# A change to a kernel

A Trainium2 kernel in raw Bass. Each change is traced through the code before it is run; then its result is given, and at the end why.

## The inputs

From the reference program:

~~~python
kernel_name = 'mk_adaln_ffn_d2_seqx_r4_6e709a'
~~~

The reference program's inputs, by name, type and shape:

~~~text
x: float32 [4, 512, 512]
fside_BxSxS_0: float32 [4, 512, 512]
cond_512: float32 [4, 128]
L0_cond_w: float32 [512]
L0_cond_u: float32 [512]
L0_ffn_router_w: float32 [512, 8]
L0_ffn_gate_w: float32 [8, 512, 512]
L0_ffn_up_w: float32 [8, 512, 512]
L0_ffn_down_w: float32 [8, 512, 512]
L0_ffn_shared_gate_w: float32 [512, 512]
L0_ffn_shared_up_w: float32 [512, 512]
L0_ffn_shared_down_w: float32 [512, 512]
L1_cond_w: float32 [512]
L1_cond_u: float32 [512]
L1_ffn_w1: float32 [2048, 512]
L1_ffn_w2: float32 [512, 2048]
~~~

## The kernel

This version passes the check below. Parts that the changes do not touch are left out, as marked.

~~~python
from contextlib import ExitStack
import concourse.bass as bass
from concourse import mybir
F32 = mybir.dt.float32
BF16 = mybir.dt.bfloat16
I32 = mybir.dt.int32
U32 = mybir.dt.uint32
ALU = mybir.AluOpType
ACT = mybir.ActivationFunctionType
AX = mybir.AxisListType
P = 128
EXP30 = 10686474581524.463
MAGIC = 12582912.0
EPS = 1e-5
class Steps:
    def __init__(self, eng, sem):
        self.eng, self.sem, self.base, self.n = eng, sem, 0, 0
    def mark(self, ins):
        self.n += 1
        ins.then_inc(self.sem, 1)
    def settle(self):
        self.eng.wait_ge(self.sem, self.base + self.n)
# ... lines 23 to 28 left out
def build(nc, x, fside, cond, w0, u0, router_w, gate_w, up_w, down_w, sh_gate, sh_up, sh_down,
          w1c, u1c, w1, w2, out, slot_rows, slot_out):
    B, T, C = x.shape
    TD = cond.shape[1]
    E = router_w.shape[1]
    F = gate_w.shape[2]
    FF = w1.shape[0]
    KC = C // P
    KF = F // P
    KG = FF // P
    TQ = T // P
    NT = B * TQ
    NCH = B * KC
    NS = NT + E - 1
    STEPS_A = 26
    NU = 2 * NT
    WE = 3 * KC * F
# ... lines 46 to 48 left out
    out_v = out.rearrange("b (q p) c -> (b q) p c", p=P)
    rows_v = slot_rows.rearrange("(s p) c -> s p c", p=P)
    moe_v = slot_out.rearrange("(s p) c -> s p c", p=P)
    w1_v = w1.rearrange("(g p) c -> g p c", p=P)
    w2_v = w2.rearrange("(r p) f -> r p f", p=P)
    def ytok_tiles(z):
        b, c = (z - 6) // 4, (z - 6) % 4
# ... lines 56 to 65 stand in the diff
        def sem(name):
            return ctx.enter_context(nc.semaphore(name))
        resid = sb("resid", [P, NT * C])
        ytok = sb("ytok", [P, NT * C])
        r1tok = ytok
        region = sb("region", [P, 2 * KC * T * 2])
        y0T = region[:, 0:2 * KC * T].rearrange("p (a k t) -> p a k t", a=2, k=KC)
# ... lines 73 to 75 left out
        w1T = w1flat.rearrange("p (k f) -> p k f", k=KC)
        w2T = w2flat.rearrange("p (g c) -> p g c", g=KG)
        wexp = sb("wexp", [P, 2 * WE])
        wsh = wexp[:, WE:2 * WE].rearrange("p (m k f) -> p m k f", m=3, k=KC)
        fk = sb("fk", [P, 2, TQ, P])
        xk = sb("xk", [P, 2, TQ, P])
        ksb = sb("ksb", [P, 2, T])
        kk = sb("kk", [P, 2, 2, T])
        ekv = sb("ekv", [P, 2, T])
        bwd_n = sb("bwd_n", [P, T + 1])
        bwd_d = sb("bwd_d", [P, T + 1])
# ... lines 87 to 98 stand in the diff
        gt1 = work[:, 3, :]
# ... lines 100 to 105 stand in the diff
        heT = sb("heT", [P, KF, P])
        oE = xk[:, :, :, :].rearrange("p a q t -> p a (q t)")
        ident = sb("ident", [P, P])
        identb = sb("identb", [P, P], BF16)
        ones = sb("ones", [P, P])
        upper = work[:, 8, 0:P]
        iota_e = sb("iota_e", [P, E])
# ... lines 113 to 116 left out
        cnd = den[:, 0, :].rearrange("p (b t) -> p b t", b=B)
        tf = sb("tf", [P, B])
        dhalf = sb("dhalf", [P, B])
        osh = sb("osh", [P, B])
        ew = sb("ew", [P, 2, KC])
        dec = sb("dec", [P, 2, KC, B])
# ... lines 123 to 134 left out
        magic = sb("magic", [P, 1])
        posn = sb("posn", [P, 2], U32)
        wq = sb("wq", [P, 2, 8])
        sc = sb("sc", [P, 2, 16])
        rsc = sb("rsc", [P, NT])
        bank = [ctx.enter_context(nc.psum_tensor(f"bank{i}", [P, 512], F32)) for i in range(8)]
        KPS, XPS, GPS, UPS, DPS, YPS, LPS, MPS = bank
# ... lines 142 to 148 left out
        s_resid = sem("s_resid")
        s_zero = sem("s_zero")
        s_ktr = sem("s_ktr")
        s_xtr = sem("s_xtr")
# ... lines 153 to 159 left out
        s_y = sem("s_y")
# ... lines 161 to 175 left out
        s_res = sem("s_res")
# ... lines 177 to 187 left out
        s_rms = sem("s_rms")
# ... lines 189 to 193 left out
        s_eu = sem("s_eu")
        s_et = sem("s_et")
        s_eh = sem("s_eh")
        s_ehtr = sem("s_ehtr")
        s_ehT = sem("s_ehT")
        s_eo = sem("s_eo")
# ... lines 200 to 205 stand in the diff
        s_mo = [sem(f"s_mo{j}") for j in range(4)]
        s_x1 = sem("s_x1")
        s_t1 = sem("s_t1")
        s_q1 = sem("s_q1")
        s_q1tr = sem("s_q1tr")
        s_q1T = sem("s_q1T")
# ... lines 212 to 233 left out
        q1 = late(11, 1).bitcast(BF16).rearrange("p (a c) -> p a c", a=2)
        q1T = late(12, 1).bitcast(BF16).rearrange("p (a k t) -> p a k t", a=2, k=KC)
        q2 = late(13, 2).bitcast(BF16)
        q2T = late(15, 2).bitcast(BF16).rearrange("p (g t) -> p g t", g=KG)
        fin = late(17, 2).rearrange("p (a c) -> p a c", a=2)
        HPS = bank[0:4]
# ... lines 240 to 246 stand in the diff
                st.settle()
            t_e = [P, NT, E]
            f = lambda k: rt[:, k, :].rearrange("p (t e) -> p t e", e=E)
            dve.wait_ge(s_lg, B)
            v_.tensor_reduce(score[:], lg[:, :, :], AX.X, ALU.max).then_inc(s_score, 1)
            dve.wait_ge(s_score, 1)
            st.mark(v_.tensor_tensor(out=f(0), in0=lg[:, :, :], in1=score[:].unsqueeze(2).to_broadcast(t_e),
                                     op=ALU.is_equal))
            st.settle()
            one(v_.tensor_tensor(out=f(1), in0=f(0), in1=iota_e[:].unsqueeze(1).to_broadcast(t_e),
                                 op=ALU.mult))
# ... lines 258 to 261 left out
        def route_2(dve, st, v_):
            def one(ins):
                st.mark(ins)
                st.settle()
# ... lines 266 to 270 left out
            one(v_.tensor_copy(g(0), MPS[:, 256:384].rearrange("p (t e) -> p e t", e=E)))
            one(v_.tensor_tensor_scan(rt[:, 1, :], ones[:], rt[:, 0, :], 0.0, ALU.mult, ALU.add))
            one(v_.tensor_tensor(out=rt[:, 2, :], in0=rt[:, 1, :], in1=rt[:, 0, :], op=ALU.subtract))
            one(v_.tensor_reduce(r(0), g(0), AX.X, ALU.add))
            one(v_.tensor_tensor(out=g(3), in0=r(0).unsqueeze(2).to_broadcast(e_t),
                                 in1=iota_j[:].unsqueeze(1).to_broadcast(e_t), op=ALU.is_gt))
            one(v_.tensor_reduce(r(1), g(3), AX.X, ALU.add))
            one(v_.tensor_tensor_scan(r(2), ones[:, 0:E], r(1), 0.0, ALU.mult, ALU.add))
            one(v_.tensor_tensor(out=r(3), in0=r(2), in1=r(1), op=ALU.subtract))
            one(v_.scalar_tensor_tensor(out=r(4), in0=r(3), scalar=float(P), in1=g(2)[:, :, 0],
                                        op0=ALU.mult, op1=ALU.subtract))
            one(v_.tensor_tensor(out=g(4), in0=g(2), in1=r(4).unsqueeze(2).to_broadcast(e_t), op=ALU.add))
            one(v_.tensor_tensor(out=f(1), in0=rt[:, 4, :].rearrange("p (e t) -> p t e", e=E),
                                 in1=MPS[:, 128:256].rearrange("p (t e) -> p t e", e=E), op=ALU.add))
            one(v_.tensor_tensor(out=f(3), in0=f(1), in1=f(5), op=ALU.mult))
# ... lines 286 to 291 left out
            one(v_.tensor_tensor(out=cmp3[:, 1, :, 0:E - 1], in0=cmp3[:, 0, :, 0:E - 1],
                                 in1=sign_e[0:1, 0:E - 1].unsqueeze(1).to_broadcast([1, 24, E - 1]),
                                 op=ALU.mult))
            one(v_.tensor_reduce(tabf[:, 0:2, 0:24], cmp3[:, :, :, 0:E - 1], AX.X, ALU.add))
            st.mark(v_.tensor_scalar(tabi[:, 0, 0:24], tabf[:, 0, 0:24], 48.0, 48.0, ALU.mult, ALU.add))
            st.mark(v_.tensor_scalar(tabi[:, 1, 0:24], tabf[:, 1, 0:24], float(WE), None, ALU.mult))
            st.mark(v_.tensor_scalar(tabi[:, 2, 0:E], rs[0:1, 2, 0:E], 1.0, None, ALU.add))
            st.settle()
# ... lines 300 to 302 left out
        def _(sp):
            sp.dma_start(fk[:, 0], f_v[0, :, :, 0:P]).then_inc(s_f[0], 16)
            sp.dma_start(xk[:, 0], x_v[0, :, :, 0:P]).then_inc(s_x[0], 16)
            with nc.allow_non_contiguous_dma(reason="vectors of 512 channels"):
                for j, v in enumerate((w0, u0, w1c, u1c)):
                    sp.dma_start(par[:, j, :], v.rearrange("(k p) -> p k", p=P)).then_inc(s_par, 16)
                sp.dma_start(cnd, cond.unsqueeze(0).to_broadcast([P, B, TD])).then_inc(s_par, 16)
                sp.dma_start(rw[:, :, :], router_w.rearrange("(k p) e -> p k e", p=P)).then_inc(s_par, 16)
            for n in range(NCH):
                if n + 1 < NCH:
                    m = n + 1
                    b, c = m // KC, m % KC
                    if m >= 2:
                        sp.wait_ge(s_ktr, m - 1)
                        sp.wait_ge(s_xtr, m - 1)
                    sp.dma_start(fk[:, m % 2], f_v[b, :, :, c * P:(c + 1) * P]).then_inc(s_f[m % 2], 16)
                    sp.dma_start(xk[:, m % 2], x_v[b, :, :, c * P:(c + 1) * P]).then_inc(s_x[m % 2], 16)
                for j, src in enumerate((w1_v[n], w2_v[n // 4, :, (n % 4) * 512:(n % 4 + 1) * 512])):
                    if n >= 1:
                        sp.wait_ge(s_stat, 2 * (n - 1) + j + 1)
                    sp.dma_start(wstat_in[:, j], src).then_inc(s_ws[j], 16)
                if n == 0:
                    for j, src in enumerate((sh_gate, sh_up, sh_down)):
                        sp.dma_start(wsh[:, j], src.rearrange("(k p) f -> p k f", p=P)).then_inc(s_wsh, 16)
                if n == 2:
                    for b in range(B):
                        sp.dma_start(resid[:, b * TQ * C:(b + 1) * TQ * C].rearrange("p (q c) -> p q c", q=TQ),
                                     x_v[b]).then_inc(s_resid, 16)
                if n == 3:
                    sp.wait_ge(s_const, N_CONST)
                if n >= 3 and n < 3 + 12:
                    for s in range(2 * (n - 3), 2 * (n - 3) + 2):
                        sp.dma_start(rows_v[s], zero).then_inc(s_zero, 16)
            for e in range(E):
                dst = wexp[:, (e % 2) * WE:(e % 2 + 1) * WE].rearrange("p (m k f) -> p m k f", m=3, k=KC)
                if e == 1:
                    for m in (NCH, NCH + 1):
# ... lines 340 to 350 stand in the diff
                if e >= 2:
                    tiles = sp.value_load(tabi[0:1, 2, e - 2:e - 1], min_val=1, max_val=NS + 1)
                    sp.wait_ge(s_eo, tiles)
                for j, src in enumerate((gate_w, up_w, down_w)):
                    sp.dma_start(dst[:, j], src[e].rearrange("(k p) f -> p k f", p=P)).then_inc(s_wl, 16)
                sp.wait_ge(s_wl, 48 * (e + 1))
            with sp.Fori(0, NT // 2) as i:
                for a in range(2):
                    sp.wait_ge(s_fin, i * 2 + (a + 2))
                    sp.dma_start(out_v[bass.ds(i * 2 + a, 1)].rearrange("o p c -> (o p) c"),
                                 fin[:, a]).then_inc(s_store[a], 16)
            for a in range(2):
                sp.wait_ge(s_store[a], 16 * (NT // 2 + 1))
        @block.gpsimd
        def _(pool):
# ... lines 366 to 375 left out
            g.affine_select(out=upper, in_=ones[:], compare_op=ALU.is_gt, fill=0.0, base=0,
# ... lines 377 to 385 left out
            g.memset(magic[:], MAGIC).then_inc(s_const, 1)
            pool.wait_ge(s_const, 6)
            g.tensor_copy(identb[:], ident[:]).then_inc(s_const, 1)
            def products(n, p):
                pool.wait_ge(s_kexp, n + 1)
                g.tensor_tensor(out=ekv[:, p], in0=kk[:, p, 0], in1=ksb[:, p], op=ALU.mult).then_inc(s_pre, 1)
                pool.wait_ge(s_pre, n + 1)
                st.mark(g.tensor_tensor(out=ksb[:, p], in0=kk[:, p, 1], in1=ksb[:, p], op=ALU.mult))
            def sums(n, p):
                pool.wait_ge(s_comb, n + 1)
                st.settle()
                st.mark(g.tensor_tensor(out=den[:, p], in0=den[:, p], in1=kk[:, p, 1], op=ALU.add))
                st.settle()
                g.tensor_tensor(out=num[:, p], in0=num[:, p], in1=ksb[:, p], op=ALU.add).then_inc(s_nd, 1)
            for z in range(STEPS_A):
# ... lines 401 to 404 left out
                if z == 19:
                    pool.wait_ge(s_zero, 16 * (NS + 1))
                    pool.wait_ge(s_pos, 1)
                    for t in range(NT):
                        pool.wait_ge(s_scaled, t + 1)
                        g.indirect_dma_start(slot_rows[:, :],
                                             bass.IndirectOffsetOnAxis(ap=pos[:, t:t + 1], axis=0),
                                             ytok[:, t * C:(t + 1) * C], None).then_inc(s_scat, 16)
                if z >= 10:
                    m = z - 10
                    pool.wait_ge(s_dn, m + 1)
                    pool.wait_ge(s_resid, 16 * B)
                    g.tensor_tensor(out=resid[:, m * C:(m + 1) * C], in0=resid[:, m * C:(m + 1) * C],
                                    in1=dn_sb, op=ALU.add).then_inc(s_res, 1)
# ... lines 419 to 429 left out
            for a in range(2):
                pool.wait_ge(s_ost[a], 16 * ((NS + 1 - a) // 2 + 1))
            for t in range(NT + 4):
                if t < NT:
                    g.indirect_dma_start(resid[:, t * C:(t + 1) * C], None, slot_out[:, :],
                                         bass.IndirectOffsetOnAxis(ap=pos[:, t:t + 1], axis=0),
# ... lines 436 to 439 left out
                if t >= 4:
# ... lines 441 to 443 left out
                    st.mark(g.tensor_tensor(out=t1[:, m % 2], in0=t1[:, m % 2], in1=r, op=ALU.mult))
                    st.settle()
                    g.tensor_tensor(out=r, in0=r, in1=t1[:, m % 2], op=ALU.add).then_inc(s_y1, 1)
        @block.scalar
        def _(act):
            st = Steps(act, s_astep)
            a_ = nc.scalar.activation
            act.wait_ge(s_par, 96)
            act.wait_ge(s_tf, 1)
            a_(tf[:], dhalf[:], ACT.Sigmoid).then_inc(s_tf, 1)
            for l in range(2):
                st.mark(a_(ew[:, l], par[:, 2 * l], ACT.Exp))
            st.settle()
            a_(ew[:, :, :], ew[:, :, :], ACT.Exp, scale=-1.0).then_inc(s_tf, 1)
            def k_copy(n, p):
                act.wait_ge(s_ktr, n + 1)
                if not isinstance(n, int) or n >= 2:
                    act.wait_ge(s_nd, n - 1)
                a_(ksb[:, p], KPS[:, :], ACT.Copy).then_inc(s_kcopy, 1)
            def k_exp(n, p):
                act.wait_ge(s_ukc, n + 1)
                a_(kk[:, p], kk[:, p], ACT.Exp).then_inc(s_kexp, 1)
            def r_out(n, b, c):
                act.wait_ge(s_rtr, n - (NCH - 1))
                act.wait_ge(s_scat, 16 * NT)
                a_(r1tok[:, bass.ds(b * (TQ * C), TQ * C)].rearrange("p (q c) -> p q c", q=TQ)
                   [:, :, c * P:(c + 1) * P], YPS[:, :].rearrange("p (q c) -> p q c", q=TQ),
                   ACT.Copy).then_inc(s_rev, 1)
            def x_tanh(n):
                act.wait_ge(s_xtr, n + 1)
# ... lines 474 to 479 stand in the diff
                    act.wait_ge(s_g, k + 1)
                    if k:
                        act.wait_ge(s_gt, k)
                    a_(gtanh, GPS[:, :], ACT.Tanh, scale=0.5).then_inc(s_tanh, 1)
                if z < NCH:
                    k_copy(z, z % 2)
                if z >= 10:
                    m = z - 10
                    act.wait_ge(s_down, m + 1)
                    if m:
                        act.wait_ge(s_res, m)
                    a_(dn_sb, DPS[:, :], ACT.Copy).then_inc(s_dn, 1)
                if z < NCH:
                    k_exp(z, z % 2)
                if 6 <= z < 22 and z % 4 == 2:
# ... lines 495 to 497 left out
                    a_(lgT, LPS[0:E, :], ACT.Copy).then_inc(s_lgT, 1)
                for q in ytok_tiles(z) if 6 <= z < 22 else ():
                    act.wait_ge(s_ytr, q + 1)
                    a_(ytok[:, q * C:(q + 1) * C], YPS[:, :], ACT.Copy).then_inc(s_ytok, 1)
                if z < NCH:
                    n = z
                    for j in range(2):
# ... lines 505 to 507 left out
                        a_(junk, wstat_in[:, j], ACT.Square,
                           accum_out=wstat[:, j, n:n + 1]).then_inc(s_stat, 1)
                    x_tanh(n)
                if z == 18:
                    act.wait_ge(s_oh, 1)
                    a_(score[:], score[:], ACT.Sigmoid).then_inc(s_score, 1)
                    act.wait_ge(s_score, 2)
                    act.wait_ge(s_ytok, NT)
                    for t in range(NT):
                        a_(ytok[:, t * C:(t + 1) * C], ytok[:, t * C:(t + 1) * C], ACT.Copy,
                           scale=score[:, t:t + 1]).then_inc(s_scaled, 1)
# ... lines 519 to 524 stand in the diff
                              ).then_inc(s_xe[p], 16)
            def xe_copy(s, p):
                act.wait_ge(s_xetr, s + 3)
                act.wait_ge(s_eu, s + 1)
                a_(xeT[:, p].rearrange("p k t -> p (k t)"), XPS[:, :], ACT.Copy).then_inc(s_xeT, 1)
            def e_tanh(s):
                act.wait_ge(s_eg, s + 1)
                act.wait_ge(s_gt, s + NT)
                a_(gtanh, GPS[:, :], ACT.Tanh, scale=0.5).then_inc(s_et, 1)
            def he_copy(s):
                act.wait_ge(s_ehtr, s + 2)
                act.wait_ge(s_eo, s + 1)
                a_(heT.rearrange("p k t -> p (k t)"), LPS[:, :], ACT.Copy).then_inc(s_ehT, 1)
            def o_copy(s, p, k):
                act.wait_ge(s_eo, s + 2)
                act.wait_ge(s_ost[p], k * 16 + 16)
                a_(oE[:, p], DPS[:, :], ACT.Copy).then_inc(s_oe, 1)
                act.wait_ge(s_oe, s + 2)
                act.dma_start(moe_v[bass.ds(s, 1)].rearrange("o p c -> (o p) c"), oE[:, p]
# ... lines 544 to 551 left out
            for p in range(2):
                xe_copy(p, p)
            e_tanh(0)
            def e_step(s, p, k, chunk=None, ratio=None, fetch=True, last=False, units=()):
                if chunk:
                    n, b, c = chunk
                    if not isinstance(n, int) or n >= NCH + 2:
# ... lines 559 to 570 stand in the diff
                    r_out(*ratio)
                he_copy(s)
                if chunk:
# ... lines 574 to 598 stand in the diff
                if not isinstance(t, int) or t >= 2:
                    act.wait_ge(s_y1, t - 1)
                a_(t1[:, a], resid[:, bass.ds(t * C, C)], ACT.Tanh, scale=0.5).then_inc(s_t1, 1)
            def q1T_copy(t, a):
                act.wait_ge(s_q1tr, t + 2)
                act.wait_ge(s_hh, t * 4 + 4)
                a_(q1T[:, a].rearrange("p k t -> p (k t)"), QPS[:, 0:512], ACT.Copy).then_inc(s_q1T, 1)
            def gelu(t, a, j):
                act.wait_ge(s_q2, t * 2 + 1)
                act.wait_ge(s_hh, t * 4 + (j + 9))
                a_(gel[:, a, j * 512:(j + 1) * 512], HPS[j][:, :], ACT.Gelu,
                   scale=sc[:, a, 4:5]).then_inc(s_gelu, 1)
            def scale_2(t, a):
                act.wait_ge(s_amax, t + 1)
                for h in range(2):
                    a_(gel[:, a, h * 1024:(h + 1) * 1024], gel[:, a, h * 1024:(h + 1) * 1024], ACT.Identity,
                       scale=sc[:, a, 6:7], bias=magic[:, 0:1]).then_inc(s_rnd, 1)
            def q2T_half(t):
                act.wait_ge(s_q2tr, t + 2)
                act.wait_ge(s_out, t + 1)
                a_(q2T[:, 0:8].rearrange("p g t -> p (g t)"), TPS[0], ACT.Copy).then_inc(s_q2Ta, 1)
            def step_1(t, a):
                at = lambda m: not isinstance(t, int) or 0 <= t + m < NT
# ... lines 622 to 644 left out
        def _(pe):
# ... lines 646 to 652 left out
            def four(out, src, idt, done):
                for q in range(4):
                    last = tr(out[:, q * P:(q + 1) * P], src(q), idt)
                last.then_inc(done, 1)
            def k_tr(n, p, count):
                pe.wait_ge(s_f[p], count)
                if not isinstance(n, int) or n >= 1:
                    pe.wait_ge(s_kcopy, n)
                four(KPS, lambda q: fk[:, p, q, :], ident[:], s_ktr)
            def r_tr(n, p):
                pe.wait_ge(s_y, n + 1)
                if not isinstance(n, int):
                    pe.wait_ge(s_rev, n - NCH)
# ... lines 666 to 676 stand in the diff
                if shared:
                    yb = y0T[:, b % 2]
                    if c == 0:
                        pe.wait_ge(s_y, 4 * (b + 1))
                        pe.wait_ge(s_par, 96)
                        if b:
                            pe.wait_ge(s_lgT, b)
                        for k in range(KC):
                            last = mm(LPS[0:E, :], rw[:, k, :], yb[:, k, :], start=k == 0, stop=k == KC - 1)
                        last.then_inc(s_lgmm, 1)
# ... lines 687 to 689 left out
                    for k in range(KC):
                        last = mm(GPS[:, :], wsh[:, 0, k, c * P:(c + 1) * P], yb[:, k, :],
                                  start=k == 0, stop=k == KC - 1)
                    last.then_inc(s_g, 1)
                if z < NCH:
                    k_tr(z, z % 2, 16 * (z // 2 + 1))
                if z >= 10:
# ... lines 697 to 700 left out
                    for j in range(KF):
                        last = mm(DPS[:, :], shT[:, m // 4 % 2, j, m % 4 * P:(m % 4 + 1) * P], wsh[:, 2, j, :],
                                  start=j == 0, stop=j == KF - 1)
                    last.then_inc(s_down, 1)
                if z < NCH:
# ... lines 706 to 708 left out
                    four(XPS, lambda q: xk[:, z % 2, q, :], ident[:], s_xtr)
                if shared:
                    if z > 6:
                        pe.wait_ge(s_h, z - 6)
                    for k in range(KC):
                        last = mm(UPS[:, :], wsh[:, 1, k, c * P:(c + 1) * P], yb[:, k, :],
                                  start=k == 0, stop=k == KC - 1)
                    last.then_inc(s_u, 1)
                    if c == 0:
# ... lines 718 to 720 left out
                        for q in range(4):
                            last = tr(MPS[:, q * E:(q + 1) * E], lgT[:, q * P:(q + 1) * P], ident[0:E, 0:E])
                        last.then_inc(s_lgtr, 1)
                    for t in ytok_tiles(z):
                        if t:
                            pe.wait_ge(s_ytok, t)
                        four(YPS, lambda k: yb[:, k, t % 4 * P:(t % 4 + 1) * P], ident[:], s_ytr)
                if z == 18:
                    pe.wait_ge(s_oh, 1)
                    mm(MPS[:, 128:256], upper, rt[:, 5, :], start=True, stop=True)
                    mm(MPS[:, 256:384], ones[:], rt[:, 5, :], start=True, stop=True).then_inc(s_cum, 1)
                if z == 19:
                    pe.wait_ge(s_wsum, 1)
                    mm(MPS[:, 384:386], ones[:], wsum[:], start=True, stop=True).then_inc(s_wtot, 1)
                for u in units_in_a(z):
                    w_tr(u)
            def e_in(s, p, k):
                pe.wait_ge(s_xe[p], k * 16 + 16)
                if not isinstance(s, int) or s >= 1:
                    pe.wait_ge(s_xeT, s)
                four(XPS, lambda q: xe[:, p, q * P:(q + 1) * P], ident[:], s_xetr)
            def e_weights(s):
                return pe.value_load(tabi[0:1, 1, bass.ds(s, 1)], min_val=0, max_val=WE)
            def e_product(m_, ps, done, at, p):
                for k in range(KC):
                    last = mm(ps[:, :], xeT[:, p, k, :], wexp[:, bass.ds(at + (m_ * KC + k) * F, F)],
                              start=k == 0, stop=k == KC - 1)
                last.then_inc(done, 1)
            def e_gate(s, p):
                loads = pe.value_load(tabi[0:1, 0, bass.ds(s, 1)], min_val=48, max_val=48 * E)
                at = e_weights(s)
                pe.wait_ge(s_wl, loads)
# ... lines 753 to 759 left out
            def e_h(s, p):
                pe.wait_ge(s_eh, s + 2)
                pe.wait_ge(s_ehT, s + 1)
                four(LPS, lambda q: hE[p][:, q * P:(q + 1) * P], ident[:], s_ehtr)
            def e_down(s):
# ... lines 765 to 767 left out
                for j in range(KF):
                    last = mm(DPS[:, :], heT[:, j, :], wexp[:, bass.ds(at + (2 * KC + j) * F, F)],
                              start=j == 0, stop=j == KF - 1)
                last.then_inc(s_eo, 1)
# ... lines 772 to 776 left out
            pe.wait_ge(s_wT, 8)
            def e_step(s, p, k, chunk=None, ratio=None, fetch=True, last=False, units=()):
                if not last:
                    e_gate(s + 1, 1 - p)
                if ratio is not None:
                    r_tr(*ratio)
                e_h(s, p)
                if chunk:
# ... lines 785 to 809 stand in the diff
                four(QPS, lambda q: q1[:, a, q * P:(q + 1) * P], identb[:], s_q1tr)
            def hidden(t, a, j):
                pe.wait_ge(s_q1T, t + 2)
                pe.wait_ge(s_gelu, t * 4 + (j + 1))
                for k in range(KC):
                    last = mm(HPS[j][:, :], q1T[:, a, k, :], w1T[:, k, j * 512:(j + 1) * 512],
                              start=k == 0, stop=k == KC - 1)
                last.then_inc(s_hh, 1)
            def q2_tr(t):
# ... lines 819 to 821 left out
                for g in range(KG):
                    last = tr(TPS[g // 8][:, g % 8 * P:(g % 8 + 1) * P], q2[:, g * P:(g + 1) * P], identb[:])
                last.then_inc(s_q2tr, 1)
            def result(t):
# ... lines 826 to 828 left out
                for g in range(KG):
                    last = mm(OPS[:, :], q2T[:, g, :], w2T[:, g, :], start=g == 0, stop=g == KG - 1)
                last.then_inc(s_out, 1)
            pe.wait_ge(s_wT, NU)
            def step_1(t, a):
                at = lambda m: not isinstance(t, int) or 0 <= t + m < NT
# ... lines 835 to 852 left out
        def _(dve):
# ... lines 854 to 862 left out
            st.mark(v_.tensor_scalar(dhalf[:], tf[:], 0.5, 0.5, ALU.mult, ALU.add))
            st.mark(v_.tensor_scalar(osh[:], tf[:], 0.1, 0.4, ALU.mult, ALU.add))
            st.settle()
            for l in range(2):
                for c in range(KC):
                    st.mark(v_.tensor_scalar(dec[:, l, c, :], dhalf[:], ew[:, l, c:c + 1], None, ALU.mult))
            st.settle()
            dve.wait_ge(s_const, N_CONST)
            def guards(n, p, l, c):
                dve.wait_ge(s_kcopy, n + 1)
                st.mark(v_.tensor_scalar(kk[:, p, 0], ksb[:, p], 30.0, None, ALU.min))
                v_.tensor_scalar(kk[:, p, 1], ksb[:, p], par[:, 2 * l + 1, c:c + 1], 30.0,
                                 ALU.add, ALU.min).then_inc(s_ukc, 1)
            def scans(n, p, l, c, b):
                dve.wait_ge(s_pre, n + 1)
                if not isinstance(n, int) or n >= 1:
                    dve.wait_ge(s_comb, n)
                if not isinstance(n, int) or n >= 2:
                    dve.wait_ge(s_y, n - 1)
                if not isinstance(n, int) or n >= NCH + 2:
                    dve.wait_ge(s_rtr, n - (NCH + 1))
                d1 = dec[:, l, c, bass.ds(b, 1)]
                d = d1.to_broadcast([P, T])
                for sums_, bwd, src in ((den, bwd_d, kk[:, p, 0]), (num, bwd_n, ekv[:, p])):
                    st.mark(v_.tensor_tensor_scan(sums_[:, p], d, src, 0.0, ALU.mult, ALU.add))
                    st.mark(v_.tensor_tensor_scan(bwd[:, 0:T][:, ::-1], d, src[:, ::-1], 0.0,
                                                  ALU.mult, ALU.add))
                st.settle()
                st.mark(v_.scalar_tensor_tensor(out=den[:, p], in0=bwd_d[:, 1:T + 1], scalar=d1,
                                                in1=den[:, p], op0=ALU.mult, op1=ALU.add))
                st.settle()
                v_.scalar_tensor_tensor(out=num[:, p], in0=bwd_n[:, 1:T + 1], scalar=d1,
                                        in1=num[:, p], op0=ALU.mult, op1=ALU.add).then_inc(s_comb, 1)
            def ratio(n, p, l, b):
                dve.wait_ge(s_nd, n + 1)
                st.mark(v_.tensor_scalar(den[:, p], den[:, p], 1e-8, None, ALU.max))
                st.settle()
                st.mark(v_.reciprocal(den[:, p], den[:, p]))
                st.settle()
                o = osh[:, bass.ds(b, 1)]
                ins = v_.scalar_tensor_tensor(out=num[:, p], in0=num[:, p], scalar=o, in1=den[:, p],
                                              op0=ALU.mult, op1=ALU.mult)
                if l:
                    ins.then_inc(s_y, 1)
                    return
                st.mark(ins)
                st.settle()
                dve.wait_ge(s_tx, n + 1)
                if b >= 2:
# ... lines 912 to 937 stand in the diff
                    dve.wait_ge(h_done, before)
                v_.scalar_tensor_tensor(out=gt1, in0=gtanh, scalar=1.0, in1=GPS[:, :],
                                        op0=ALU.add, op1=ALU.mult).then_inc(s_gt, 1)
# ... lines 941 to 946 stand in the diff
                    guards(z, z % 2, 0, z % KC)
                if 6 <= z < 22:
                    b, c = (z - 6) // 4, (z - 6) % 4
                    dve.wait_ge(s_gt, z - 5)
                    dve.wait_ge(s_u, z - 5)
                    if b >= 2:
                        dve.wait_ge(s_down, 4 * (b - 1))
                    v_.scalar_tensor_tensor(out=shT[:, b % 2, c, :], in0=gt1, scalar=0.5, in1=UPS[:, :],
                                            op0=ALU.mult, op1=ALU.mult).then_inc(s_h, 1)
                    if c == 0:
# ... lines 957 to 964 stand in the diff
                if z == 18:
                    v_.tensor_reduce(wsum[:], wstat[:, :, :], AX.X, ALU.add).then_inc(s_wsum, 1)
                if z == 19:
                    dve.wait_ge(s_wtot, 1)
                    v_.tensor_scalar(wq[:, :, 0:1], MPS[:, 384:386].rearrange("p (j o) -> p j o", o=1),
                                     1.0 / (FF * C), EPS, ALU.mult, ALU.max).then_inc(s_sq, 1)
                if z == 21:
                    w = lambda k: wq[:, :, k:k + 1]
                    def one(ins):
                        st.mark(ins)
                        st.settle()
                    dve.wait_ge(s_sq, 2)
                    one(v_.reciprocal(w(2), w(1)))
                    one(v_.tensor_tensor(out=w(3), in0=w(2), in1=w(2), op=ALU.mult))
                    one(v_.tensor_tensor(out=w(3), in0=w(3), in1=w(0), op=ALU.mult))
                    one(v_.tensor_scalar(w(3), w(3), -0.5, 1.5, ALU.mult, ALU.add))
# ... lines 981 to 991 stand in the diff
                if not isinstance(s, int) or s >= 1:
                    dve.wait_ge(s_ehtr, s)
                v_.scalar_tensor_tensor(out=hE[p], in0=gt1, scalar=0.5, in1=UPS[:, :],
                                        op0=ALU.mult, op1=ALU.mult).then_inc(s_eh, 1)
# ... lines 996 to 1035 stand in the diff
            S = lambda a, j: sc[:, a, j:j + 1]
            def round_1(t, a):
                y = r1tok[:, bass.ds(t * C, C)]
                dve.wait_ge(s_y1, t + 1)
                small(v_.tensor_reduce(S(a, 0), y, AX.X, ALU.max, apply_absolute_value=True))
                small(v_.tensor_scalar(S(a, 0), S(a, 0), EPS, 1.0 / 127.0, ALU.max, ALU.mult))
                small(v_.reciprocal(S(a, 1), S(a, 0)))
                dve.wait_ge(s_gelu, t * 4)
                st.mark(v_.tensor_scalar(S(a, 4), S(a, 0), wq[:, 0, 5:6], None, ALU.mult))
                small(v_.tensor_scalar(y1, y, S(a, 1), MAGIC, ALU.mult, ALU.add))
                if not isinstance(t, int) or t >= 2:
                    dve.wait_ge(s_q1tr, t)
                v_.tensor_scalar(q1[:, a], y1, MAGIC, 127.0, ALU.subtract, ALU.min).then_inc(s_q1, 1)
            def largest(t, a):
                for h in range(2):
                    dve.wait_ge(s_gelu, t * 4 + (2 * h + 6))
                    st.mark(v_.tensor_reduce(S(a, 8 + h), gel[:, a, h * 1024:(h + 1) * 1024], AX.X, ALU.max,
                                             apply_absolute_value=True))
                st.settle()
                small(v_.tensor_tensor(out=S(a, 5), in0=S(a, 8), in1=S(a, 9), op=ALU.max))
                small(v_.tensor_scalar(S(a, 5), S(a, 5), EPS, 1.0 / 127.0, ALU.max, ALU.mult))
                st.mark(v_.tensor_scalar(rsc[:, bass.ds(t, 1)], S(a, 5), wq[:, 1, 5:6], None, ALU.mult))
                v_.reciprocal(S(a, 6), S(a, 5)).then_inc(s_amax, 1)
            def round_2(t, a):
                for h in range(2):
                    dve.wait_ge(s_rnd, t * 2 + (h + 1))
                    dve.wait_ge(s_q2tr, t + 1)
                    v_.tensor_scalar(q2[:, h * 1024:(h + 1) * 1024], gel[:, a, h * 1024:(h + 1) * 1024],
                                     MAGIC, 127.0, ALU.subtract, ALU.min).then_inc(s_q2, 1)
            def finish(t, a, k):
                dve.wait_ge(s_out, t + 2)
                dve.wait_ge(s_store[a], k * 16 + 16)
                v_.scalar_tensor_tensor(out=fin[:, a], in0=OPS[:, :], scalar=rsc[:, bass.ds(t, 1)],
                                        in1=resid[:, bass.ds(t * C, C)], op0=ALU.mult, op1=ALU.add
# ... lines 1070 to 1074 left out
            dve.wait_ge(s_eo, NS + 1)
            def step_1(t, a, k=None):
                at = lambda m: not isinstance(t, int) or 0 <= t + m < NT
# ... lines 1078 to 1121 left out
~~~

## The check

Each version is built for the chip and then run in the instruction-level simulator with its race detector on. The run must end, and the outputs must be finite and agree with the reference within bounds. A version can fail by a data race, a semaphore race, a deadlock, NaN or inf, wrong values, a read of memory that it has not written, or a refusal by the build. The simulator fills memory that was never written with NaN and refuses most reads of bytes that still belong to an earlier tile.

## Change 1, to the kernel above

~~~diff
--- before.py
+++ after.py
@@ -56,10 +56,20 @@
         if b == B - 1:
             return range(4 * b, 4 * b + 4) if c == 0 else ()
         return [4 * b + q for q in ((), (0,), (1, 2), (3,))[c]]
+    def w1_unit(u, v):
+        return (u, u % 2, 16 * (u // 2 + 1), 0, v, 0)
+    def w2_unit(i, c):
+        if c < 0:
+            i, c = i - 1, c + 4
+        return (i * 4 + (NU // 4 + c), c % 2, i * 32 + 16 * (NU // 8 + c // 2 + 1), 1, i, c)
     def units_in_a(z):
-        return range(2 * (z - 22), 2 * (z - 22) + 2) if z >= 22 else ()
-    def units_at(s):
-        return range(8 + 4 * (s - NT), 12 + 4 * (s - NT)) if NT <= s < NT + 6 else ()
+        return [w1_unit(u, u) for u in (2 * (z - 22), 2 * (z - 22) + 1)] if z >= 22 else []
+    def units_late(s):
+        k = 2 * (s - NT)
+        return [w1_unit(3 * NU // 4 + k + h, NU // 4 + k + h) for h in range(2)] if s < NT + 4 else []
+    def unit_rows(unit):
+        u, a, loads, j, r, c = unit
+        return w2_v[bass.ds(r, 1), :, c * 512:(c + 1) * 512].rearrange("o p f -> (o p) f") if j else w1_v[r]
     with ExitStack() as ctx:
         def sb(name, shape, dt=F32):
             return ctx.enter_context(nc.sbuf_tensor(name, shape, dt))
@@ -87,12 +97,7 @@
         num = sb("num", [P, 2, T])
         den = sb("den", [P, 2, T])
         tx = sb("tx", [P, 2, T])
-        wraw_a = xk[:, :, :, :].rearrange("p a q t -> p a (q t)")
-        wraw_e = fk[:, :, :, :].rearrange("p a q t -> p a (q t)")
-        txflat = tx[:, :, :].rearrange("p a t -> p (a t)").bitcast(BF16)
-        above = txflat[:, 0:512]
-        below = txflat[:, 512:1024]
-        wtern = txflat[:, 1024:2048].rearrange("p (a t) -> p a t", a=2)
+        wraw = tx
         work = sb("work", [P, 9, 512])
         wstat_in = work[:, 0:2, :]
         gtanh = work[:, 2, :]
@@ -100,6 +105,8 @@
         junk = work[:, 4, :]
         dn_sb = work[:, 5, :]
         zero = work[:, 6, :]
+        wtern_a = xk[:, 0, :, :].rearrange("p q t -> p (q t)").bitcast(BF16)
+        wtern_b = dn_sb.bitcast(BF16)
         xe = work[:, 0:2, :]
         xeT = work[:, 7:9, :].rearrange("p a (k t) -> p a k t", k=KC)
         hE = [junk, zero]
@@ -200,6 +207,7 @@
         s_oe = sem("s_oe")
         s_ost = [sem("s_ost0"), sem("s_ost1")]
         s_wr = [sem("s_wr0"), sem("s_wr1")]
+        s_wrnd = sem("s_wrnd")
         s_tern = sem("s_tern")
         s_wtr = sem("s_wtr")
         s_wT = sem("s_wT")
@@ -240,7 +248,13 @@
         QPS = bank[4][:, :].bitcast(BF16)
         TPS = [bank[5][:, :].bitcast(BF16), bank[6][:, :].bitcast(BF16)]
         OPS = bank[7]
-        WPS = [KPS[:, :].bitcast(BF16), MPS[:, :].bitcast(BF16)]
+        def unit_tern(unit):
+            u, a = unit[0:2]
+            return (wtern_a if isinstance(u, int) and u < NU // 4 else wtern_b)[:, a * 512:(a + 1) * 512]
+        def unit_bank(unit):
+            u, a = unit[0:2]
+            free = isinstance(u, int) and not NU // 4 <= u < 3 * NU // 4
+            return (KPS if free and a == 0 else MPS)[:, 0:256].bitcast(BF16)
         def route_1(dve, st, v_):
             def one(ins):
                 st.mark(ins)
@@ -340,11 +354,11 @@
                         sp.wait_ge(s_ktr, m - 1)
                         sp.dma_start(fk[:, m % 2], f_v[0, :, :, m % KC * P:(m % KC + 1) * P]
                                      ).then_inc(s_f[m % 2], 16)
-                    sp.wait_ge(s_xtr, NCH)
+                    sp.wait_ge(s_y, NCH)
                     for u in range(8):
                         if u >= 2:
                             sp.wait_ge(s_tern, u - 1)
-                        sp.dma_start(wraw_a[:, u % 2], w1_v[u]).then_inc(s_wr[u % 2], 16)
+                        sp.dma_start(wraw[:, u % 2], w1_v[u]).then_inc(s_wr[u % 2], 16)
                     sp.wait_ge(s_down, NT)
                 if e == 2:
                     sp.wait_ge(s_tab, 1)
@@ -474,6 +488,16 @@
                 if n >= 2:
                     act.wait_ge(s_y, n - 1)
                 a_(tx[:, n % 2], XPS[:, :], ACT.Tanh, scale=0.5).then_inc(s_tx, 1)
+            def unit_round(unit):
+                u, a, loads, j = unit[0:4]
+                act.wait_ge(s_rms, 1)
+                act.wait_ge(s_wr[a], loads)
+                a_(wraw[:, a], wraw[:, a], ACT.Identity, scale=wq[:, j, 4:5], bias=magic[:, 0:1]
+                   ).then_inc(s_wrnd, 1)
+            def unit_load(unit):
+                u, a = unit[0:2]
+                act.wait_ge(s_tern, u - 1)
+                act.dma_start(wraw[:, a], unit_rows(unit)).then_inc(s_wr[a], 16)
             for z in range(STEPS_A):
                 if 6 <= z < 22:
                     k = z - 6
@@ -519,6 +543,8 @@
                 if z == 20:
                     act.wait_ge(s_sq, 1)
                     a_(wq[:, :, 1:2], wq[:, :, 0:1], ACT.Sqrt).then_inc(s_sq, 1)
+                for unit in units_in_a(z):
+                    unit_round(unit)
             def xe_load(s, p):
                 act.wait_ge(s_xetr, s + 1)
                 act.dma_start(xe[:, p], rows_v[bass.ds(s, 1)].rearrange("o p c -> (o p) c")
@@ -559,12 +585,12 @@
                         act.wait_ge(s_ktr, n - 1)
                         act.dma_start(fk[:, p], f_v[bass.ds(b, 1), :, :, c * P:(c + 1) * P
                                                     ].rearrange("o p q c -> (o p) q c")).then_inc(s_f[p], 16)
+                for unit in units:
+                    unit_load(unit)
                 if fetch:
                     xe_load(s + 2, p)
                 if k is not None:
                     o_copy(s - 1, 1 - p, k)
-                for u in units[0:2]:
-                    unit_load(u)
                 if not last:
                     e_tanh(s + 1)
                 if ratio:
@@ -574,25 +600,23 @@
                     k_copy(n, p)
                 if fetch:
                     xe_copy(s + 2, p)
-                for u in units[2:4]:
-                    unit_load(u)
+                for unit in units:
+                    unit_round(unit)
                 if chunk:
                     k_exp(n, p)
-            def unit_load(u):
-                act.wait_ge(s_tern, u - 1)
-                src = w1_v[u] if u < NT else w2_v[(u - NT) // 4, :, (u - NT) % 4 * 512:((u - NT) % 4 + 1) * 512]
-                act.dma_start(wraw_e[:, u % 2], src).then_inc(s_wr[u % 2], 16)
             for s in range(4):
-                e_step(s, s % 2, (s - 1) // 2 if s else None, (NCH + s, 0, s), (NCH, 0, 0) if s == 3 else None)
+                e_step(s, s % 2, (s - 1) // 2 if s else None, (NCH + s, 0, s), (NCH, 0, 0) if s == 3 else None,
+                       units=[w2_unit(0, s)])
             with act.Fori(1, 4) as i:
                 for c in range(KC):
                     e_step(i * KC + c, c % 2, i * 2 + ((c + 1) // 2 - 1), (i * KC + (NCH + c), i, c),
-                           (i * KC + (NCH + c - 3), i + (c + 1) // KC - 1, (c + 1) % KC))
+                           (i * KC + (NCH + c - 3), i + (c + 1) // KC - 1, (c + 1) % KC),
+                           units=[w2_unit(i, c)])
             act.wait_ge(s_ktr, 2 * NCH)
             for s in range(NT, NS):
                 n = NCH + s - 3
                 e_step(s, s % 2, (s - 1) // 2, None, (n, B - 1, n % KC) if n < 2 * NCH else None,
-                       s + 2 < NS, s == NS - 1, units_at(s))
+                       s + 2 < NS, s == NS - 1, units_late(s))
             o_copy(NS - 1, (NS - 1) % 2, (NS - 1) // 2)
             def tanh_1(t, a):
                 act.wait_ge(s_x1, t + 1)
@@ -666,11 +690,12 @@
                 elif n > NCH:
                     pe.wait_ge(s_rev, n - NCH)
                 four(YPS, lambda q: num[:, p, q * P:(q + 1) * P], ident[:], s_rtr)
-            def w_tr(u):
+            def w_tr(unit):
+                u = unit[0]
                 pe.wait_ge(s_tern, u + 1)
-                if u >= 2:
-                    pe.wait_ge(s_wT, u - 1)
-                four(WPS[u % 2], lambda q: wtern[:, u % 2, q * P:(q + 1) * P], identb[:], s_wtr)
+                if not isinstance(u, int) or u >= 2:
+                    pe.wait_ge(s_wT, u - 1 if isinstance(u, int) and not NU // 4 <= u <= 3 * NU // 4 else u)
+                four(unit_bank(unit), lambda q: unit_tern(unit)[:, q * P:(q + 1) * P], identb[:], s_wtr)
             for z in range(STEPS_A):
                 b, c = (z - 6) // 4, (z - 6) % 4
                 shared = 6 <= z < 22
@@ -785,25 +810,23 @@
                     k_tr(*chunk)
                 if fetch:
                     e_in(s + 2, p, k + 1)
-                for u in units[0:2]:
-                    w_tr(u)
+                for unit in units:
+                    w_tr(unit)
                 if not last:
                     e_up(s + 1, 1 - p)
                 e_down(s)
-                for u in units[2:4]:
-                    w_tr(u)
             for s in range(4):
                 e_step(s, s % 2, s // 2, (NCH + s, s % 2, 16 * ((NCH + s) // 2 + 1)),
-                       (NCH, 0) if s == 3 else None)
+                       (NCH, 0) if s == 3 else None, units=[w2_unit(0, s - 1)] if s else ())
             with pe.Fori(1, 4) as i:
                 for c in range(KC):
                     e_step(i * KC + c, c % 2, i * 2 + c // 2,
                            (i * KC + (NCH + c), c % 2, i * 32 + 16 * ((NCH + c) // 2 + 1)),
-                           (i * KC + (NCH + c - 3), (c + 1) % 2))
+                           (i * KC + (NCH + c - 3), (c + 1) % 2), units=[w2_unit(i, c - 1)])
             for s in range(NT, NS):
                 n = NCH + s - 3
                 e_step(s, s % 2, s // 2, None, (n, n % 2) if n < 2 * NCH else None,
-                       s + 2 < NS, s == NS - 1, units_at(s))
+                       s + 2 < NS, s == NS - 1, [w2_unit(3, 3)] if s == NT else units_late(s - 1))
             def q1_tr(t, a):
                 pe.wait_ge(s_q1, t + 1)
                 pe.wait_ge(s_q1T, t + 1)
@@ -912,26 +935,19 @@
                     dve.wait_ge(s_ytr, 4 * (b - 1))
                 v_.scalar_tensor_tensor(out=y0T[:, b % 2, n % KC, :], in0=tx[:, p], scalar=1.0, in1=num[:, p],
                                         op0=ALU.add, op1=ALU.mult).then_inc(s_y, 1)
-            def tern(u, raw):
-                j, a = u // NT, u % 2
-                dve.wait_ge(s_wr[a], 16 * (u // 2 + 1))
-                if u:
-                    dve.wait_ge(s_tern, u)
-                st.mark(v_.tensor_scalar(above, raw[:, a], wq[:, j, 4:5], 0.5, ALU.mult, ALU.is_gt))
-                st.mark(v_.tensor_scalar(below, raw[:, a], wq[:, j, 4:5], -0.5, ALU.mult, ALU.is_lt))
-                st.settle()
-                if u >= 2:
+            def tern(unit):
+                u, a = unit[0:2]
+                dve.wait_ge(s_wrnd, u + 1)
+                if not isinstance(u, int) or u >= 2:
                     dve.wait_ge(s_wtr, u - 1)
-                v_.tensor_tensor(out=wtern[:, a], in0=above, in1=below, op=ALU.subtract).then_inc(s_tern, 1)
-            def w_out(u):
+                v_.tensor_scalar(unit_tern(unit), wraw[:, a], MAGIC, 1.0, ALU.subtract, ALU.min
+                                 ).then_inc(s_tern, 1)
+            def w_out(unit):
+                u, a, loads, j, r, c = unit
                 dve.wait_ge(s_wtr, u + 1)
-                src = WPS[u % 2][:, 0:512].rearrange("p (k t) -> p k t", k=4)
-                if u < NT:
-                    dst = w1T[:, :, u * P:(u + 1) * P]
-                else:
-                    r, v = (u - NT) // 4, (u - NT) % 4
-                    dst = w2T[:, v * 4:(v + 1) * 4, r * P:(r + 1) * P]
-                v_.tensor_copy(dst, src).then_inc(s_wT, 1)
+                dst = w2T[:, c * 4:(c + 1) * 4, bass.ds(r * P, P)] if j else w1T[:, :, r * P:(r + 1) * P]
+                v_.tensor_scalar(dst, unit_bank(unit).rearrange("p (k t) -> p k t", k=4), -1.0, None, ALU.max
+                                 ).then_inc(s_wT, 1)
             def gate_t(count, tanh_done, h_done, before):
                 dve.wait_ge(tanh_done, count)
                 if not isinstance(before, int) or before > 0:
@@ -941,6 +957,8 @@
             for z in range(STEPS_A):
                 if 6 <= z < 22:
                     gate_t(z - 5, s_tanh, s_h, z - 6)
+                if 2 <= z < NCH + 2:
+                    ratio(z - 2, z % 2, 0, (z - 2) // KC)
                 if 1 <= z <= NCH:
                     scans(z - 1, (z - 1) % 2, 0, (z - 1) % KC, (z - 1) // KC)
                 if z < NCH:
@@ -957,8 +975,6 @@
                         dve.wait_ge(s_lgtr, b + 1)
                         v_.tensor_copy(lg[:, 4 * b:4 * b + 4, :].rearrange("p t e -> p (t e)"),
                                        MPS[:, 0:4 * E]).then_inc(s_lg, 1)
-                if 2 <= z < NCH + 2:
-                    ratio(z - 2, z % 2, 0, (z - 2) // KC)
                 if z == 18:
                     route_1(dve, st, v_)
                     route_2(dve, st, v_)
@@ -981,11 +997,10 @@
                     one(v_.tensor_tensor(out=w(4), in0=w(3), in1=w(2), op=ALU.mult))
                     one(v_.reciprocal(w(5), w(4)))
                     v_.tensor_scalar(w(6), w(5), 1.0 / 127.0, None, ALU.mult).then_inc(s_rms, 1)
-                us = list(units_in_a(z))
-                for u in us:
-                    tern(u, wraw_a)
-                for u in us:
-                    w_out(u)
+                for unit in units_in_a(z):
+                    tern(unit)
+                for unit in units_in_a(z):
+                    w_out(unit)
             def e_hidden(s, p):
                 dve.wait_ge(s_gt, s + (NT + 1))
                 dve.wait_ge(s_eu, s + 3)
@@ -996,40 +1011,39 @@
             dve.wait_ge(s_zero, 16 * (NS + 1))
             gate_t(1, s_et, s_eh, 1)
             e_hidden(0, 0)
-            def e_step(s, p, chunk=None, scan=None, done=None, last=False, units=()):
+            def e_step(s, p, chunk=None, scan=None, done=None, last=False, units=(), before=()):
                 if not last:
                     gate_t(s + 2, s_et, s_eh, s + 2)
                 if scan:
                     scans(*scan)
                 if chunk:
                     guards(*chunk)
-                for u in units[0:2]:
-                    tern(u, wraw_e)
-                for u in units[0:2]:
-                    w_out(u)
+                for unit in before:
+                    w_out(unit)
+                for unit in units:
+                    tern(unit)
                 if not last:
                     e_hidden(s + 1, 1 - p)
-                for u in units[2:4]:
-                    tern(u, wraw_e)
-                for u in units[2:4]:
-                    w_out(u)
                 if done:
                     ratio(*done)
             for s in range(4):
                 n = NCH + s
                 e_step(s, s % 2, (n, s % 2, 1, s), (n - 1, (s - 1) % 2, 1, s - 1, 0) if s >= 1 else None,
-                       (n - 2, s % 2, 1, 0) if s >= 2 else None)
+                       (n - 2, s % 2, 1, 0) if s >= 2 else None,
+                       units=[w2_unit(0, s)], before=[w2_unit(0, s - 1)] if s else ())
             with dve.Fori(1, 4) as i:
                 st.enter(i, 4 * (2 + 5 + 1), 1)
                 for c in range(KC):
                     n = i * KC + (NCH + c)
                     e_step(i * KC + c, c % 2, (n, c % 2, 1, c),
                            (i * KC + (NCH + c - 1), (c + 1) % 2, 1, (c + 3) % KC, i + (c + 3) // KC - 1),
-                           (i * KC + (NCH + c - 2), c % 2, 1, i + (c + 2) // KC - 1))
+                           (i * KC + (NCH + c - 2), c % 2, 1, i + (c + 2) // KC - 1),
+                           units=[w2_unit(i, c)], before=[w2_unit(i, c - 1)])
                 st.leave(3)
             for s in range(NT, NS):
                 e_step(s, s % 2, None, (2 * NCH - 1, 1, 1, KC - 1, B - 1) if s == NT else None,
-                       (NCH + s - 2, s % 2, 1, B - 1) if s <= NT + 1 else None, s == NS - 1, units_at(s))
+                       (NCH + s - 2, s % 2, 1, B - 1) if s <= NT + 1 else None, s == NS - 1,
+                       units_late(s), [w2_unit(3, 3)] if s == NT else units_late(s - 1))
             def small(ins):
                 st.mark(ins)
                 st.settle()
~~~

### Trace

1. The diff, in order.
 - Unit tuples replace unit numbers. `w1_unit`/`w2_unit` give (u, slot a, load count, matrix, row, column).
 - `wraw = tx` replaces the xk/fk staging.
 - `wtern_a` lies in `xk[:, 0]`; `wtern_b = dn_sb.bitcast(BF16)` lies in `work[:, 5]`.
 - New semaphore `s_wrnd`.
 - Transposes use KPS or MPS, columns 0:256.
 - SP waits `s_y` NCH instead of `s_xtr`.
 - ACT gains `unit_round` (in place) and `unit_load`; units also run in e_steps 0..15.
 - PE `w_tr` has new `s_wT` thresholds.
 - DVE `tern` is one instruction, and `w_out` clamps at -1.
 - `ratio` moves ahead of `scans` in phase A.

2. Unit numbering. NT=16, NU=32, and the 26 steps fit NCH=16. Phase A z=22..25 gives u=0..7. E steps 0..15 give u=8+s: `i*4 + (8 + c)`. Steps 16..19 give u=24..31 with rows v=8..15. Load counts: u=8 needs 16*(4+0+1)=80 on s_wr[0], the fifth even load; u=23 (i=3, c=3) needs 96+16*6=192, the twelfth odd load. `w2_unit(i, -1)` becomes (i-1, 3), u=4i+7, the unit before. All 16 w1 and 16 w2 units appear once.

3. Does `wraw = tx` overwrite live tanh data? The last tx reader is `ratio(15)`, which increments `s_y` to 16, and SP waits `s_y` NCH before its first load. Layer 1 of `ratio` returns before touching tx. Reload: `act.wait_ge(s_tern, u - 1)` means tern(u-2) has read the slot. `unit_round` waits `s_wr[a]` for its exact count, with one load in flight per slot. This closes.

4. Does `wtern_a` meet x chunks or oE? DVE's first write waits `s_wrnd`, which follows `s_wr`, SP's `s_y` wait, DVE's `s_tx` wait and ACT's `s_xtr` wait, so the xk transposes are over. ACT later writes oE[:, 0] in `o_copy`, after `s_eo`, which a PE matmul issued behind w_tr(7) increments; the Trainium skill's TensorE page says matmuls complete in program order. Ordered.

5. PSUM. u=0..7 alternates KPS and MPS, and w_tr(u) waits `s_wT` u-1, so w_out(u-2) has finished with that bank. MPS routing reads ended by z=19 on DVE, before tern(1). For 8<=u<=24 the wait is `s_wT` u, so MPS is empty before each write. u=24 takes KPS; tern(24) follows guards(31), which waited `s_kcopy` 32. u=25 waits 24, so w_out(23) has left MPS. u=26 waits 25, so KPS has been read. `pe.wait_ge(s_wT, 8)` covers k_tr(16) after u=6. No collision.

6. Does moving `ratio` hang phase A? At z it waits `s_nd` z-1, that is sums(z-2). `k_copy(z)` already waits `s_nd` z-1 before guards(z) can run, so sums(z-2) cannot depend on guards(z). At z=10, `s_ytr` 4 needs PE z=9, which needs only DVE work through z=9. No cycle.

7. E-step cycle check, s=1, u=9. DVE: w_out(8) waits w_tr(8) in PE step 1, which needs tern(8) from DVE step 0. tern(9) waits ACT unit_round(9), behind xe_copy(3), behind PE e_in(3); e_in precedes w_tr(8). PE e_up(2) follows w_tr(8), and e_hidden(2) follows tern(9). A middle trip (i=2) has the same shape with register thresholds. At s=16 PE transposes u=23, DVE copies it out, and ACT rounds 24 and 25. At s=20 only 30 and 31 are drained. Nothing circular.

8. Numbers. ACT gives w*scale+MAGIC, then subtract and min 1 into bf16 as small integers, with max -1 after the transpose. A half rounds to the even 0, agreeing with the strict comparisons removed. The bf16 transpose writes contiguous even runs. Values agree.

9. Does `wtern_b` meet the old user of `dn_sb`? Writers and readers in phase A: ACT at z=25 (m=15) runs `a_(dn_sb, DPS[:, :], ACT.Copy).then_inc(s_dn, 1)`. Pool then waits `s_dn` 16, reads `in1=dn_sb` and increments `s_res` to 16. ACT waits `s_res` only to m, so 15 at the last step. The new writer is tern(8) in DVE e_step(0), bytes `work[:, 5, 0:256]`.

10. Which wait of tern(8) implies `s_res` 16? DVE from z=25 on: units 6 and 7, `s_zero`, gate_t(1), e_hidden(0, 0), gate_t(2), guards(16), then `s_wrnd` 9 and `s_wtr` 7. In e_step(0) `scan` is None, so no `s_pre` 17 from Pool. guards(16) waits `s_kcopy` 17; that k_copy waits `s_nd` 15, which Pool reached long before z=25.

11. The `s_wrnd` 9 branch: unit_round(8) waits `s_rms` 1 and `s_wr[0]` 80; its load waits `s_tern` 7. ACT ahead of it in step 0: xe_load(2), e_tanh(1), he_copy(0), k_copy, xe_copy(2), all fed by PE or DVE. PE's printed step-0 waits lead to ACT, DVE and DMA. `k` is None at s=0, so no o_copy. tern(9) and later are ordered, since scans(16) at s=1 waits `s_pre` 17, issued by Pool after the add; tern(8) alone is not.

12. Left-out lines of ACT (544 to 551) and PE (753 to 776) could hold an `s_res` wait. The printed lines show none beyond m, and the diff adds none. The Trainium skill's architecture page says engines run in parallel and synchronise only through semaphores, so Pool's usually early finish orders nothing.

13. Weighing. Staging, banks, counts, cycles and values hold. The unresolved access is DVE's first write of `wtern_b` against Pool's last read of `dn_sb` at m=15, on shared bytes with no printed ordering. The forecast is a data race there; a pass would need an unseen wait that covers Pool's last add, such as one on the sixteenth `s_res`.

Verdict before the run: it fails with a data race (chance of passing: 22 in 100).

### Result

The version failed with a data race.

~~~text
RaceCondition: Single-core race (core 0)
WRITE(work) without proper synchronization with prior op READ(work) which is Pool instruction #114, but this WRITE is only synchronized with Pool instructions through #113.
Prior Instruction I-630 :  PL TensorTensor wait:S[s_resid]>=64 out=[dt.float32@resid_set+7680:[[8192, 128], [1, 512]]] in=[dt.float32@resid_set+7680:[[8192, 128], [1, 512]], dt.float32@work_set+2560:[[4608, 128], [1, 512]]] op=AluOpType.add  update:S[s_res]++1
Current Instruction I-6334 : DVE TensorScalarPtr wait:S[s_wtr]>=7 out=[dt.bfloat16@work_set+5120:[[9216, 128], [1, 512]]] in=[dt.float32@tx_set:[[1024, 128], [1, 512]], 12582912, 1] op0=AluOpType.subtract reverse0=False op1=AluOpType.min reverse1=False apply_transpose=False is_tensor_scalar_addr=False is_scalar_tensor_tensor=False is_tensor_tensor_scan=False negate_second_output=False  update:S[s_tern]++1
~~~

## Trying a fix

Steps 9 to 11 found this fault. Pool's `s_res` add reads `work` from byte 2560*4 = 10240; DVE's bf16 write at 5120*2 starts on that byte. `wait:S[s_wtr]>=7` marks `tern` of unit 8. DVE needs `s_res` 16 before it.

~~~diff
--- before.py
+++ after.py
@@ -1010,4 +1010,5 @@
                                         op0=ALU.mult, op1=ALU.mult).then_inc(s_eh, 1)
             dve.wait_ge(s_zero, 16 * (NS + 1))
+            dve.wait_ge(s_res, NT)
             gate_t(1, s_et, s_eh, 1)
             e_hidden(0, 0)
~~~

Pool makes sixteen `s_res` increments, the last on the add at z=25, so the wait orders every `dn_sb` read before all `wtern_b` writes. That add needs `s_dn` 16 and `s_down` 16, fed by DVE work already issued in phase A, so no cycle appears. No Steps count changes. The remaining risk is a second fault behind the first, perhaps in the loop units or in a left-out line. Chance of passing: 85 in 100.

The patched version passed the check.

The pass confirms that the patch cures the fault; the patched version was not run on a chip. The wait stands before `gate_t(1, s_et, s_eh, 1)`, so it also holds back gating, `e_hidden(0, 0)` and `guards(16)`, none of which touches `dn_sb`; their overlap with Pool's last add is given up. A wait just before the first `units` loop of DVE's `e_step`, at s=0, would order the pair more narrowly.

## Why change 1 failed

The deciding rule is from the Trainium skill's architecture page: engines run in parallel, synchronise only through semaphores, and unsynced access to one memory is a real hazard. Before the change `wtern` lay in `tx`, so DVE's ternary writes missed `dn_sb`, whose ACT rewrites `act.wait_ge(s_res, m)` covered. After it, `tern` of unit 8 writes `wtern_b` on those bytes and no wait of DVE leads to the sixteenth `s_res`, so on a chip Pool's last add could read overwritten bytes.

The trace in hindsight. The forecast of a data race was right, and steps 9 and 10 decided it. Step 1 is wrong that ACT gains `unit_load`: the diff also removes an older `unit_load(u)` from ACT, so the change rewrites it for unit tuples and moves it; nothing in the forecast turns on this. Step 11 has one false remark, "all fed by PE or DVE": `k_copy` for n=16 also waits on Pool's `s_nd`, at 15, as step 10 says; that does not reach the last add. Its claim that `s_pre` 17 orders tern(9) rests on left-out Pool lines. Step 12's doubt about a hidden `s_res` wait is settled by the message. The run of the patched version showed no second fault.

To carry over. When a change gives an old scratch buffer a new writer, find the wait or chain of waits that orders the old user's last read before the new write; a reuse wait that lags one trip behind does not by itself cover the final read.
